# A change to a kernel

A Trainium2 kernel in raw Bass. Each change is traced through the code before it is run; then its result is given, and at the end why.

## The inputs

From the reference program:

~~~python
kernel_name = 'mk_seq_preln_d1_jaxref_r8_d4a0fb'
~~~

The reference program's inputs, by name, type and shape:

~~~text
L0_attn_x: float32 [2, 1024, 128]
L0_attn_Wq: float32 [512, 128]
L0_attn_Wk: float32 [512, 128]
L0_attn_Wv: float32 [1024, 128]
L0_attn_Wg: float32 [1024, 128]
L0_attn_Wo: float32 [128, 1024]
L0_attn_gn_weight: float32 [1024]
L0_attn_gn_bias: float32 [1024]
L0_ffn_centroids: float32 [8, 128]
L0_ffn_ln_g: float32 [8, 128]
L0_ffn_ln_b: float32 [8, 128]
L0_ffn_W1: float32 [8, 128, 512]
L0_ffn_b1: float32 [8, 512]
L0_ffn_W2: float32 [8, 512, 128]
L0_ffn_b2: float32 [8, 128]
~~~

## The kernel

This version passes the check below. Parts that the changes do not touch are left out, as marked.

~~~python
from contextlib import ExitStack
import numpy as np
import concourse.bass as bass
from concourse import mybir
F32 = mybir.dt.float32
F32R = mybir.dt.float32r
I32 = mybir.dt.int32
U32 = mybir.dt.uint32
ALU = mybir.AluOpType
ACT = mybir.ActivationFunctionType
AX = mybir.AxisListType
ds = bass.ds
P = 128
B, T, HID = 2, 1024, 128
H, D, V = 8, 64, 128
NC = T // P
HP = H // 2
E, F = 8, 512
FC = F // P
EPS = 1e-5
NTOK = B * T
# ... lines 22 to 28 stand in the diff
ROWS = E * NTOK + (SLOTS - NT) * P
GATE_BANKS = (1, 2, 3, 0)
W_PARTS = tuple(slice(512 * i, 512 * i + 512) for i in range(6))
# ... lines 32 to 37 left out
ROT = 2 * D
KEY = 3 * H * D // 2
C_ROT = _col(NC * ROT)
C_EPS = _col(NC * H)
C_KEY = _col(NC * KEY)
C_MASK = _col(P)
C_TRI = _col(P)
C_SLOT = _col(SLOTS)
C_SLOT_ROW = _col(SLOTS)
C_FIRST = _col(E)
C_STEP = _col(E * NT)
C_TOK = _col(NT)
C_ONES = _col(P)
C_ALL = _at
def constants():
# ... lines 53 to 72 left out
    c[:, C_STEP] = np.tile(P * np.arange(NT), E)
# ... lines 74 to 77 left out
def preln_retention_moe_kernel(nc, x_in, wqkvg_in, wo_in, gn_in, cen_in, lng_in, lnb_in,
                               w1_in, b1_in, w2_in, b2_in, const_in, out):
    ctx = ExitStack()
    with ctx:
        def sb(name, shape, dt=F32):
            return ctx.enter_context(nc.sbuf_tensor(name, shape, dt))
        def sem(name):
            return ctx.enter_context(nc.semaphore(name))
        bucket = nc.dram_tensor("bucket", (ROWS, ROW), F32, kind="Internal").ap()
        cst = sb("cst", [P, C_ALL])
# ... lines 88 to 104 left out
        rot_q = sb("rot_q", [P, B, 512])
# ... lines 106 to 110 left out
        state = sb("state", [P, B, HP * V])
# ... lines 112 to 133 left out
        bankA, bankB, bankC, bankD = [ctx.enter_context(nc.psum_tensor(f"bank{c}", [P, 512], F32)) for c in "ABCD"]
        ring = [bankA, bankD, bankB, bankC]
        bankU = [[ctx.enter_context(nc.psum_tensor(f"bankU{b}{par}", [P, 512], F32)) for par in range(2)] for b in range(B)]
        route = sb("route", [P, 128])
        best, first = [route[:, 2 * k:2 * k + 2] for k in range(2)]
# ... lines 139 to 142 left out
        chosen, before = [counts[:, k, :].bitcast(F32).rearrange("p (b e) -> p b e", b=B) for k in range(2)]
        tri_ones = sb("tri_ones", [P, 2, P], F32R)
        ntile, tile_end, zero8 = [route[0:1, 80 + 8 * k:88 + 8 * k] for k in range(3)]
        to_row = sb("to_row", [P, B], U32)
        to_row_6 = sb("to_row_6", [P, B], U32)
        rows_6 = rot_k[:, :, :, :].rearrange("p a b n -> p (a b n)")[:, 0:B * ROW].rearrange("p (b n) -> p b n", b=B)
        plan = rot_sin[0:1, :, :].rearrange("p a n -> p (a n)")
        over = plan[:, 0:E * NT].rearrange("p (e j) -> p e j", e=E)
        below = plan[:, 128:128 + LATE * E].rearrange("p (k e) -> p k e", e=E)
        below2 = plan[:, 320:320 + LATE * (E - 1)].rearrange("p (k e) -> p k e", e=E - 1)
        passed, begun, ahead, home = [plan[:, 512 + 32 * k:512 + 32 * k + LATE] for k in range(4)]
        expert_i = sb("expert_i", [1, SLOTS], I32)
        row_i = sb("row_i", [1, SLOTS], I32)
        early_end = route[0:1, 104:105 + E]
        early_done = route[0:1, 114:114 + E]
        left, step_back = [route[0:1, 52 + 8 * k:60 + 8 * k] for k in range(2)]
        late_row = plan[:, 704:704 + LATE]
        sgf = sg[:, :, :, :].rearrange("p a h n -> p (a h n)")
        erow = w_raw[:, 0:LOADS * ROW].rearrange("p (r n) -> p r n", r=LOADS)
        eout = sgf[:, 1024:1536].rearrange("p (r n) -> p r n", r=RING)
        resid = sgf[:, 1536:2048].rearrange("p (r n) -> p r n", r=RING)
        exT = sgf[:, 2048:2048 + 2 * P].rearrange("p (a t) -> p a t", a=2)
        hidT = sgf[:, 2560:3584].rearrange("p (a c t) -> p a c t", a=2, c=FC)
# ... lines 166 to 178 stand in the diff
        cos_t, sin_t = rot_t[:, :, 0:D], rot_t[:, :, D:ROT]
        key_t = cst[:, C_KEY].rearrange("p (n m) -> p n m", n=NC)
        kcos_t = key_t[:, :, 0:H * D // 2].rearrange("p n (h d) -> p n h d", h=H)
        ksin_t = key_t[:, :, H * D // 2:KEY]
        eps_t = cst[:, C_EPS].rearrange("p (n h) -> p n h", n=NC)
        mask_t = cst[:, C_MASK].unsqueeze(1).broadcast_to([P, HP, P])
# ... lines 185 to 220 left out
        fill_in = [sem(f"fill_in{n}") for n in range(NC)]
# ... lines 222 to 225 left out
        chosen_done, rank_mm, rank_read, to_row_done, id_done = (
            sem(n) for n in ("chosen_done", "rank_mm", "rank_read", "to_row_done", "id_done"))
        plan_done = sem("plan_done")
        e_in = [sem(f"e_in{i}") for i in range(LOADS)]
        e_out = [sem(f"e_out{i}") for i in range(RING)]
        totals_mm = sem("totals_mm")
# ... lines 232 to 239 stand in the diff
            sem(n) for n in ("early_y", "early_resid_done", "early_out_done", "early_stored"))
        block = ctx.enter_context(nc.Block())
        @block.sync
        def _(sp):
            def load_experts():
                sp.dma_start(w1[:, :], w1_in).then_inc(w1_in_sem, 16)
                sp.dma_start(w2[:, :, :, :], w2_in).then_inc(w2_in_sem, 16)
                sp.dma_start(b1[:, :], b1_in).then_inc(b_in[0], 16)
                sp.dma_start(b2_rep[:, :], b2_in.partition_broadcast(P)).then_inc(b_in[1], 16)
            def load_keys_table(n0, n1, done):
                cols = slice(C_KEY.start + n0 * KEY, C_KEY.start + n1 * KEY)
                sp.dma_start(cst[:, cols], const_in[:, cols]).then_inc(done, 16)
            x_rows = x_in.rearrange("b (n p) d -> p b n d", p=P)
            sp.dma_start(x_all[:, :, 0, :], x_rows[:, :, 0, :]).then_inc(x_in_sem[0], 16)
            for i, s in enumerate(W_PARTS):
                sp.dma_start(w_raw[:, s], wqkvg_in[:, s]).then_inc(w_in[i], 16)
                if i == 0:
                    sp.dma_start(cst[:, C_ID], const_in[:, C_ID]).then_inc(id_in, 16)
                elif i == 1:
                    sp.dma_start(x_all[:, :, 1, :], x_rows[:, :, 1, :]).then_inc(x_in_sem[1], 16)
                elif i == 3:
                    first = slice(C_ROT.start, C_ROT.start + ROT)
                    sp.dma_start(cst[:, first], const_in[:, first]).then_inc(c_in[0], 16)
                    load_keys_table(0, 1, c_in[0])
            rest = slice(C_ROT.start + ROT, C_EPS.stop)
            sp.dma_start(cst[:, rest], const_in[:, rest]).then_inc(k_in[0], 16)
            for b in range(B):
                sp.dma_start(x_all[:, b, 2:NC, :], x_rows[:, b, 2:NC, :]).then_inc(x_in_sem[2], 16)
            sp.dma_start(cst[:, C_MASK.start:C_ALL], const_in[:, C_MASK.start:C_ALL]).then_inc(c_in[1], 16)
            sp.dma_start(gn[:, :, :], gn_in).then_inc(small_in, 16)
            sp.dma_start(cen[:, :], cen_in).then_inc(small_in, 16)
            sp.dma_start(lng[:, :], lng_in).then_inc(small_in, 16)
            sp.dma_start(lnb[:, :], lnb_in).then_inc(small_in, 16)
            sp.dma_start(wo[:, :, :], wo_in).then_inc(wo_in_sem, 16)
            load_keys_table(1, 2, k_in[0])
            load_keys_table(2, NC, k_in[1])
            sp.wait_ge(filled, 1)
            blocks = bucket[0:E * NTOK, :].rearrange("(e n p r) c -> p e n (r c)", e=E, n=NC, p=P)
            fill_row = fill[:, :].unsqueeze(1)
            for n in range(NC):
                sp.dma_start(blocks[:, :, n, :], fill_row.broadcast_to([P, E, 2 * ROW])).then_inc(fill_in[n], 16)
            sp.dma_start(bucket[E * NTOK:ROWS, :].rearrange("(k p) c -> p k c", p=P),
                         fill_row[:, :, 0:ROW].broadcast_to([P, SLOTS - NT, ROW])).then_inc(fill_in[NC - 1], 16)
            load_experts()
            def first_row(g):
                return sp.value_load(row_i[0:1, g:g + 1], min_val=0, max_val=ROWS - P)
            def load_rows(g, r):
# ... lines 287 to 316 stand in the diff
            def link(ins):
                chain["n"] += 1
                ins.then_inc(pool_chain, 1)
                pool.wait_ge(pool_chain, chain["base"] + chain["n"])
# ... lines 321 to 328 left out
            def rstd_heads(n, b):
                pool.wait_ge(u_var, 2 * n + b + 1)
                link(rstd(rs_u[:, b, :], ve_u[:, b, :]))
                pool.tensor_tensor(nb_u[:, b, :], mean_u[:, b, :], rs_u[:, b, :], ALU.mult).then_inc(u_rstd, 1)
# ... lines 333 to 335 left out
            def gate(n, j):
                pool.wait_ge(za_done, 4 * n + j + 1)
                y = yT[:, 2 * j:2 * j + 2, :].rearrange("p h n -> p (h n)")
                pool.tensor_tensor(y, y, sg[:, ds(n % 2, 1), 2 * j:2 * j + 2, :].rearrange("p a h n -> p (a h n)"),
                                   ALU.mult).then_inc(y_done, 1)
            def name_rows(n, buf=rows):
                pool.tensor_copy(buf[:, :, 2 * HID:2 * HID + 1].rearrange("p b c -> p (b c)").bitcast(U32),
                                 cst[:, C_TOK][:, ds(n * B, B)]).then_inc(id_done, 1)
# ... lines 344 to 356 left out
            def add_rows(n, stored, buf=rows):
# ... lines 358 to 362 left out
                pool.tensor_tensor(buf[:, :, 0:HID], x2[:, :, :], z2[:, :, :], ALU.add).then_inc(rs_done, 1)
# ... lines 364 to 380 left out
                    rstd_tokens(n - 1)
                    add_rows(n - 1, n - 1 if prev2 else None)
# ... lines 383 to 388 stand in the diff
                                   ALU.add).then_inc(early_resid_done, 1)
            def last_step():
                n = NC - 1
                pool.wait_ge(early_plan, 1)
# ... lines 393 to 400 left out
                add_rows(n - 1, None, rows_6)
                pool.wait_ge(fill_in[n - 1], 16)
                rows_ready(n - 1)
                to_bucket(rows_6, to_row_6, pay_out_6)
                rstd_tokens(n)
                add_rows(n, n - 1)
# ... lines 407 to 413 stand in the diff
                    pool.wait_ge(x_var, i + 1)
                link(rstd(rs_x[:, c], ve_x[:, c]))
                pool.tensor_tensor(nb_x[:, c], mean_x[:, c], rs_x[:, c], ALU.mult).then_inc(x_nb, 1)
# ... lines 417 to 420 left out
            pool.tensor_tensor(w_lo[:, values], w_raw[:, values], w_hi[:, values].bitcast(F32), ALU.subtract).then_inc(v_lo_done, 1)
# ... lines 422 to 427 left out
            rstd_x(3, slice(4 * B, NT))
            for n in range(2, NC - 1):
                step(n, True, True)
            last_step()
            def store(rows_out, g):
                return pool.indirect_dma_start(out=out.rearrange("b t d -> (b t) d"), in_=rows_out, in_offset=None,
# ... lines 434 to 448 stand in the diff
        def _(act):
            def normalise_x(n):
# ... lines 451 to 453 left out
                for b in range(B):
                    a = act.activation(xn[:, b, :], x_all[:, b, ds(n, 1), :].rearrange("p a d -> p (a d)"), ACT.Identity,
                                       scale=rs_x[:, ds(n * B + b, 1)], bias=nb_x[:, ds(n * B + b, 1)])
                a.then_inc(xn_done, 1)
            def x_high(n):
                act.wait_ge(xT_mm, n + 1)
                act.activation(xT_hi[:, :, :].rearrange("p b t -> p (b t)"), bankU[0][1][:, 0:B * P], ACT.Copy).then_inc(xT_hi_done, 1)
# ... lines 461 to 494 left out
            def step(n, prev, next2):
# ... lines 496 to 506 left out
                if prev:
# ... lines 508 to 511 left out
                    copy_logits(n - 1, bankU[0][0])
                    copy_qk(n + 1, 0)
                copy_qk(n + 1, 1)
# ... lines 515 to 521 stand in the diff
                act.wait_ge(early_h, a + 1)
                if a >= 2:
                    act.wait_ge(early_y, a - 1)
                for c in range(FC):
                    ins = act.activation(early_hid[:, a % 2, c, :], early_h_bank[a % 2][:, c * P:(c + 1) * P], ACT.Relu,
                                         bias=b1[:, ds(e * FC + c, 1)])
                ins.then_inc(early_hid_done, 1)
            def last_step():
# ... lines 530 to 532 left out
                act.wait_ge(early_plan, 1)
                act.wait_ge(b_in[0], 16)
                experts = []
                for a in range(EARLY):
                    experts.append(act.value_load(expert_i[0:1, a:a + 1], min_val=0, max_val=E - 1))
                normalise_heads(n, 0, range(H)).then_inc(z_done, 1)
                copy_x2(n - 1, bankB)
                normalise_heads(n, 1, range(0, H, 2)).then_inc(z_done, 1)
# ... lines 541 to 553 stand in the diff
            for i, s in enumerate(W_PARTS):
                act.wait_ge(w_in[i], 16)
                act.activation(w_hi[:, s], w_raw[:, s], ACT.Copy).then_inc(w_hi_done, 1)
                if i == 0:
                    x_high(0)
                elif i == 3:
# ... lines 560 to 572 left out
            with act.Fori(2, NC - 2) as n:
                step(n, True, True)
            step(NC - 2, True, False)
            last_step()
            act.wait_ge(plan_done, 1)
            for w in (w1_in_sem, w2_in_sem):
# ... lines 579 to 585 stand in the diff
                               ACT.Copy).then_inc(w2_done, 1)
            fetch_weights(0)
            fetch_weights(1)
            for k in range(LATE - 2):
# ... lines 590 to 594 left out
        def _(pe):
# ... lines 596 to 599 left out
            def x_turn(n):
                pe.wait_ge(xn_done, n + 1)
                for b in range(B):
                    mm = pe.transpose(bankU[0][1][:, b * P:(b + 1) * P], xn[:, b, :], ident)
                mm.then_inc(xT_mm, 1)
# ... lines 605 to 612 left out
            def project_g(n, prev3):
                pe.wait_ge(xT_lo_done, n + 1)
                for j in range(4) if isinstance(n, int) and n == 0 else GATE_BANKS:
                    if isinstance(n, int) and n == 0:
                        pe.wait_ge(w_lo_done, j // 2 + 1)
                    else:
                        pe.wait_ge(rot_mul, 4 * n + j + 1)
                        if j == 0 and prev3:
                            pe.wait_ge(rank_read, n - 2)
                    for c in (2 * j, 2 * j + 1):
                        s = slice(c * P, (c + 1) * P)
                        mm = split3(ring[j][:, (c % 2) * 256:(c % 2) * 256 + 256], w_hi[:, s], w_lo[:, s],
                                    xT_hi[:, :, :].rearrange("p b t -> p (b t)"), xT_lo[:, :, :].rearrange("p b t -> p (b t)"))
                    mm.then_inc(g_mm, 1)
# ... lines 627 to 645 left out
            def turn_z(n, logits_read, has_x, pairs=range(4)):
# ... lines 647 to 649 left out
                for j in pairs:
# ... lines 651 to 654 left out
                    for h in (2 * j, 2 * j + 1):
                        for b in range(B):
                            c = (h % 2) * 256 + b * P
                            mm = pe.transpose(bankU[j // 2][j % 2][:, c:c + P], z[:, b, h * V:(h + 1) * V], ident)
                    mm.then_inc(zT_mm, 1)
            def turn_qk(n, odd):
                for i in range(4):
                    pe.wait_ge(rot_add, 4 * n + i + 1)
                    pe.wait_ge(v_low_done if i < 2 else v_high_done, 2 * n + i % 2 + 1)
                    for p in range(HP):
                        mm = pe.transpose(ring[i][:, p * P:(p + 1) * P], rotated_at(odd, i)[:, p * P:(p + 1) * P], ident)
                    mm.then_inc(qkT_mm, 1)
# ... lines 667 to 671 left out
            def scores(n, b):
                pe.wait_ge(qkT_done[b], 2 * n + 2)
                for h in range(H):
# ... lines 675 to 677 left out
                    mm = pe.matmul(ring[2 * b + par][:, p * P:(p + 1) * P], k, q, start=True, stop=True)
                    if h >= H - 2:
                        mm.then_inc(sc_mm, 1)
            def project_out_pair(n, j):
                pe.wait_ge(y_dve, j + 2)
                for h in (2 * j, 2 * j + 1):
                    for b in range(B):
                        mm = pe.matmul([bankC, bankU[0][0]][b][:, 0:HID], yT[:, h, b * P:(b + 1) * P], wo[:, h, :],
                                       start=(h == 0), stop=(h == H - 1))
                return mm
            def project_out(n, gates=4):
                pe.wait_ge(y_done, 4 * n + gates)
                for b in range(B):
                    for h in range(H):
                        mm = pe.matmul(bankA[:, b * HID:(b + 1) * HID], yT[:, h, b * P:(b + 1) * P], wo[:, h, :],
                                       start=(h == 0), stop=(h == H - 1))
                mm.then_inc(wo_mm, 1)
            def retain(n, b, prev):
# ... lines 696 to 707 left out
                for p in range(HP):
                    for par in range(2):
                        h = 2 * p + par
                        mm = pe.matmul(bankU[b][par][:, p * V:(p + 1) * V], prob[:, b, par, p * P:(p + 1) * P],
                                       v_sb[:, b, h * V:(h + 1) * V], start=not prev, stop=True, skip_group_check=True)
                mm.then_inc(u_mm, 1)
            def update_state(n, b, odd):
                pe.wait_ge(sg_done, 4 * n + 6 + b)
                for h in range(H):
                    par, p = h % 2, h // 2
                    mm = pe.matmul([bankB, bankC][b][par * D:(par + 1) * D, p * V:(p + 1) * V],
                                   rotated_at(odd, 2 * b + 1)[:, h * D:(h + 1) * D], v_sb[:, b, h * V:(h + 1) * V], start=True, stop=True)
                mm.then_inc(st_mm, 1)
            def turn_x2(n, bank):
                pe.wait_ge(x2_done, n + 1)
                for b in range(B):
                    mm = pe.transpose(bank[:, b * P:(b + 1) * P], x2[:, b, :], ident)
                mm.then_inc(x2T_mm, 1)
            def logits(n, bank):
                pe.wait_ge(x2T_done, n + 1)
                for b in range(B):
                    mm = pe.matmul(bank[:, 256 + b * E:256 + (b + 1) * E], x2T[:, b, :], centred[:, :], start=True, stop=True)
                mm.then_inc(lg_mm, 1)
# ... lines 731 to 757 left out
            def spare_matmuls(count, left=ident, right=cst[:, C_TRI]):
                for _ in range(count):
                    pe.matmul(bankD[:, 0:P], left, right, start=True, stop=True)
            def totals(o):
                for i, r in enumerate((before_r, chosen_r)):
                    mm = pe.matmul(o, tri_ones[:, 1, :], r[:, (B - 1) * E:B * E], start=(i == 0), stop=(i == 1))
                mm.then_inc(totals_mm, 1)
            def early_turn(a):
                pe.wait_ge(e_in[a], 16)
# ... lines 767 to 781 stand in the diff
                    pe.wait_ge(x2_done, NC)
# ... lines 783 to 793 stand in the diff
                n = NC - 1
                scores(n, 0)
# ... lines 796 to 799 left out
                totals(bankA[:, 256 + B * E:256 + B * E + E])
# ... lines 801 to 804 left out
                pe.wait_ge(rank_read, n - 1)
                pe.wait_ge(totals_read, 1)
# ... lines 807 to 809 left out
                spare_matmuls(2)
                turn_x2(n - 1, bankB)
                spare_matmuls(2)
                logits(n - 1, bankB)
# ... lines 814 to 839 stand in the diff
            pe.wait_ge(id_in, 16)
            x_turn(0)
            spare_matmuls(3, fill[:, 0:P], fill[:, 0:P])
# ... lines 843 to 849 left out
            pe.matmul(bankU[0][0][:, 256:256 + E], cst[:, C_ONES], cen[:, :], start=True, stop=True).then_inc(cen_mm, 1)
# ... lines 851 to 853 left out
            with pe.Fori(1, NC // 2 - 1) as m:
                for odd in range(2):
# ... lines 856 to 864 stand in the diff
                elif k == 1:
                    pe.wait_ge(early_out_done, 3)
                pe.transpose([bankA, bankB][k % 2][:, 0:P], erow[:, g % LOADS, HID:2 * HID], ident).then_inc(ezT_mm, 1)
            def first_layer(k):
                pe.wait_ge(w1_done, k + 1)
                pe.wait_ge(exT_done, k + 1)
# ... lines 871 to 877 stand in the diff
                    mm = pe.matmul(bankU[0][k % 2][:, c * P:(c + 1) * P], w1_cur[:, k % 2, c * P:(c + 1) * P], exT[:, k % 2, :],
                                   start=True, stop=True)
                mm.then_inc(h_mm, 1)
            def second_layer(k):
                pe.wait_ge(w2_done, k + 1)
                last = k == LATE - 1
                if not last:
                    pe.wait_ge(hid_done, k + 1)
# ... lines 886 to 902 stand in the diff
                    turn_rows(k + 2)
                if k >= 1:
                    second_layer(k - 1)
            second_layer(LATE - 1)
        @block.vector
        def _(eng):
            chain = {"base": 0, "n": 0}
            def link(ins):
                chain["n"] += 1
                ins.then_inc(dve, 1)
                eng.wait_ge(dve, chain["base"] + chain["n"])
# ... lines 914 to 920 left out
            def x_low(n):
                eng.wait_ge(xT_hi_done, n + 1)
                eng.tensor_tensor(xT_lo[:, :, :].rearrange("p b t -> p (b t)"), bankU[0][1][:, 0:B * P],
                                  xT_hi[:, :, :].rearrange("p b t -> p (b t)").bitcast(F32), ALU.subtract).then_inc(xT_lo_done, 1)
            def rotate(n, i):
# ... lines 926 to 937 left out
                eng.tensor_tensor(rot_sin[:, i % 2, :].rearrange("p (h s d) -> p h s d", h=H, s=2), src[:, :, ::-1, :], sin,
                                  ALU.mult).then_inc(rot_mul, 1)
            def head_stats(n, b):
# ... lines 941 to 945 left out
                eng.scalar_tensor_tensor(out=ve_u[:, b, :], in0=tmp_u[1], scalar=1.0 / V,
                                         in1=eps_t[:, ds(n, 1), :].rearrange("p a h -> p (a h)"),
                                         op0=ALU.mult, op1=ALU.add).then_inc(u_var, 1)
            def gate(n, j):
                eng.wait_ge(za_done, 4 * n + j + 1)
                y = yT[:, 2 * j:2 * j + 2, :].rearrange("p h n -> p (h n)")
                eng.tensor_tensor(y, y, sg[:, n % 2, 2 * j:2 * j + 2, :].rearrange("p h n -> p (h n)"), ALU.mult).then_inc(y_dve, 1)
# ... lines 953 to 958 left out
            def state_add(n, b, has_prev):
                eng.wait_ge(st_mm, 2 * n + b + 1)
                bank = [bankB, bankC][b]
                if has_prev:
                    ins = eng.tensor_tensor(state[:, b, :], bank[:, :], state[:, b, :], ALU.add)
# ... lines 964 to 975 left out
            def place_tokens(n, bank, stored=0, at=0, place=to_row):
# ... lines 977 to 980 left out
                for b in range(B):
                    ins = eng.scalar_tensor_tensor(out=placed[:, b, :], in0=bank[:, at + b * E:at + (b + 1) * E], scalar=home_row[:, b:b + 1],
                                                   in1=chosen[:, b, :], op0=ALU.add, op1=ALU.mult)
                ins.then_inc(rank_read, 1)
                eng.wait_ge(rank_read, n + 1)
# ... lines 986 to 1003 left out
            def token_stats(n):
# ... lines 1005 to 1010 left out
                eng.tensor_scalar(ve_z[:, B:2 * B], tmp_z[1], (1.0 + EPS) / P, EPS * EPS, ALU.mult, ALU.add).then_inc(z_var, 1)
            def add_residual(n):
                eng.wait_ge(wo_mm, n + 1)
                eng.tensor_tensor(x2[:, :, :], x_all[:, :, ds(n, 1), :].rearrange("p b a d -> p b (a d)"),
                                  bankA[:, 0:B * HID].rearrange("p (b d) -> p b d", b=B), ALU.add).then_inc(x2_done, 1)
            def add_last_residual(n):
# ... lines 1017 to 1019 left out
                for b in range(B):
                    ins = eng.tensor_tensor(x2[:, b, :], x_all[:, b, n, :], [bankC, bankU[0][0]][b][:, 0:HID], ALU.add)
# ... lines 1022 to 1027 left out
            def scale_rows(n, stored, buf=rows):
                if stored is not None:
                    for b in range(B):
                        eng.wait_ge(pay_out[b], 16 * stored)
                eng.wait_ge(z_rstd, n + 1)
                for b in range(B):
                    ins = eng.tensor_scalar(buf[:, b, HID:2 * HID], x2[:, b, :], mean_z[:, b:b + 1], rs_row[:, b:b + 1], ALU.add, ALU.mult)
                ins.then_inc(rn_done, 1)
            def step(n, prev2, prev, next2):
# ... lines 1037 to 1047 left out
                if prev and not prev2:
                    merge_x(slice(4 * B, NT)).then_inc(x_late_var, 1)
# ... lines 1050 to 1069 left out
            def plan_early(total):
                full = plan[:, 0:E * (NT - 2 * B)].rearrange("p (e j) -> p e j", e=E)
                eng.wait_ge(totals_mm, 1)
                eng.wait_ge(rank_mm, NC - 2)
                eng.tensor_tensor(full, total.unsqueeze(2).broadcast_to([1, E, NT - 2 * B]),
                                  cst[0:1, C_STEP].rearrange("p (e j) -> p e j", e=E)[:, :, 1:NT - 2 * B + 1],
                                  ALU.is_ge).then_inc(totals_read, 1)
                eng.wait_ge(totals_read, 1)
# ... lines 1078 to 1081 left out
                under, under2 = below[:, 0:EARLY, :], below2[:, 0:EARLY, :]
# ... lines 1083 to 1085 left out
                link(eng.tensor_reduce(passed[:, 0:EARLY], under, AX.X, ALU.add))
                link(eng.tensor_reduce(begun[:, 0:EARLY], under2, AX.X, ALU.add))
                link(eng.scalar_tensor_tensor(out=ahead[:, 0:EARLY], in0=begun[:, 0:EARLY], scalar=-float(P),
                                              in1=cst[0:1, C_SLOT_ROW][:, 0:EARLY], op0=ALU.mult, op1=ALU.add))
                eng.scalar_tensor_tensor(out=row_i[:, 0:EARLY], in0=passed[:, 0:EARLY], scalar=float(NTOK), in1=ahead[:, 0:EARLY],
                                         op0=ALU.mult, op1=ALU.add)
# ... lines 1092 to 1097 stand in the diff
                eng.tensor_tensor(early_out[:, a, :], early_y_bank[a][:, 0:HID], early_resid[:, a, :], ALU.add).then_inc(early_out_done, 1)
            def last_step():
                n = NC - 1
                mask_scores(n, range(3))
                plan_early(bankA[0:1, 256 + B * E:256 + B * E + E])
                place_tokens(n - 2, bankA, at=256)
# ... lines 1104 to 1107 left out
                add_residual(n - 1)
                token_stats(n - 1)
                normalise_heads(n, 1, range(1, H, 2))
# ... lines 1111 to 1127 stand in the diff
                        ins = eng.bn_stats(st_x[:, n * B + b, :], x_all[:, b, n, :])
                return ins
            def merge_x(c):
                merge_stats(st_x[:, c, :], mean_x[:, c], [t[:, c] for t in tmp_x])
                return eng.tensor_scalar(ve_x[:, c], tmp_x[1][:, c], 1.0 / P, EPS, ALU.mult, ALU.add)
# ... lines 1133 to 1144 left out
            for i, s in enumerate(W_PARTS[0:4]):
                eng.wait_ge(w_hi_done, i + 1)
                eng.tensor_tensor(w_lo[:, s], w_raw[:, s], w_hi[:, s].bitcast(F32), ALU.subtract).then_inc(w_lo_done, 1)
# ... lines 1148 to 1153 left out
            for i in range(4):
                rotate(0, i)
                if i == 0:
                    eng.wait_ge(w_hi_done, 6)
                    eng.tensor_tensor(w_lo[:, W_PARTS[5]], w_raw[:, W_PARTS[5]], w_hi[:, W_PARTS[5]].bitcast(F32),
                                      ALU.subtract).then_inc(w_lo_done, 1)
# ... lines 1160 to 1162 left out
            eng.scalar_tensor_tensor(out=centred[:, :], in0=bankU[0][0][:, 256:256 + E], scalar=-1.0 / HID, in1=cen[:, :],
                                     op0=ALU.mult, op1=ALU.add).then_inc(cen_done, 1)
# ... lines 1165 to 1173 left out
            with eng.Fori(2, NC - 2) as n:
                chain.update(base=(n - 2) * links + base, n=0)
                step(n, True, True, True)
                assert chain["n"] == links, chain["n"]
# ... lines 1178 to 1187 stand in the diff
            link(eng.tensor_tensor_scan(tile_end, left, zero8, 0.0, ALU.add, ALU.add))
            link(eng.tensor_tensor(below, tile_end.unsqueeze(1).broadcast_to([1, LATE, E]),
                                   cst[0:1, C_SLOT][:, 0:LATE].unsqueeze(2).broadcast_to([1, LATE, E]), ALU.is_le))
            eng.tensor_tensor(below2, below[:, :, 0:E - 1], step_back[:, 0:E - 1].unsqueeze(1).broadcast_to([1, LATE, E - 1]), ALU.mult)
            link(eng.tensor_reduce(passed, below, AX.X, ALU.add))
# ... lines 1193 to 1206 stand in the diff
                if k >= RING:
                    eng.wait_ge(eo_done, k - 3)
                eng.wait_ge(e_in[g % LOADS], 16 * (g // LOADS + 1))
                eng.tensor_tensor(resid[:, k % RING, :], erow[:, g % LOADS, 0:HID], b2_rep[:, ds(e * HID, HID)],
                                  ALU.add).then_inc(resid_done, 1)
            def hidden(k):
# ... lines 1213 to 1223 left out
                if k < LATE - 1:
                    ins.then_inc(hid_done, 1)
            def finish(k):
                eng.wait_ge(y_mm, k + 1)
                eng.wait_ge(resid_done, k + 1)
# ... lines 1229 to 1241 stand in the diff
def kernel(L0_attn_x, L0_attn_Wq, L0_attn_Wk, L0_attn_Wv, L0_attn_Wg, L0_attn_Wo, L0_attn_gn_weight, L0_attn_gn_bias,
           L0_ffn_centroids, L0_ffn_ln_g, L0_ffn_ln_b, L0_ffn_W1, L0_ffn_b1, L0_ffn_W2, L0_ffn_b2):
# ... lines 1244 to 1268 left out
~~~

## The check

Each version is built for the chip and then run in the instruction-level simulator with its race detector on. The run must end, and the outputs must be finite and agree with the reference within bounds. A version can fail by a data race, a semaphore race, a deadlock, NaN or inf, wrong values, a read of memory that it has not written, or a refusal by the build. The simulator fills memory that was never written with NaN and refuses most reads of bytes that still belong to an earlier tile.

## Change 1, to the kernel above

~~~diff
--- before.py
+++ after.py
@@ -22,7 +22,9 @@
 NT = NTOK // P
 SLOTS = NT + E - 1
 EARLY = NT - 2 * B - (E - 1)
-LATE = SLOTS - EARLY
+MID = B
+AHEAD = EARLY + MID
+LATE = SLOTS - AHEAD
 RING = 4
 LOADS = 11
 ROW = 2 * HID + 8
@@ -166,13 +168,14 @@
         w1_cur = qkT[:, 0:2, :]
         w2_cur = v_sb[:, :, :].rearrange("p b (r n) -> p (b r) n", n=F)
         b1_cur = sb("b1_cur", [P, RING, FC])
-        early_w = cst[:, C_KEY.start:C_KEY.start + 2 * EARLY * F].rearrange("p (i a n) -> p i a n", i=2, a=EARLY)
-        early_xT = state[:, :, :].rearrange("p b n -> p (b n)")[:, 0:EARLY * P].rearrange("p (a t) -> p a t", a=EARLY)
-        early_resid = rot_q[:, :, :].rearrange("p b n -> p (b n)")[:, 0:EARLY * HID].rearrange("p (a d) -> p a d", a=EARLY)
+        early_at = [C_KEY.start + 2 * F * a for a in range(EARLY + 1)] + [C_ROT.start]
+        early_w = [cst[:, c:c + 2 * F].rearrange("p (i n) -> p i n", i=2) for c in early_at]
+        early_xT = state[:, :, :].rearrange("p b n -> p (b n)")[:, 0:AHEAD * P].rearrange("p (a t) -> p a t", a=AHEAD)
+        early_resid = rot_q[:, :, :].rearrange("p b n -> p (b n)")[:, 0:AHEAD * HID].rearrange("p (a d) -> p a d", a=AHEAD)
         prob_flat = prob[:, :, :, :].rearrange("p b r n -> p (b r n)")
         early_hid = prob_flat[:, 0:2 * F].rearrange("p (a c t) -> p a c t", a=2, c=FC)
-        early_out = prob_flat[:, 2 * F:2 * F + EARLY * HID].rearrange("p (a d) -> p a d", a=EARLY)
-        early_y_bank = [bankU[1][1], bankU[0][0], bankB, bankC, bankU[1][1]]
+        early_out = prob_flat[:, 2 * F:2 * F + AHEAD * HID].rearrange("p (a d) -> p a d", a=AHEAD)
+        early_y_bank = [bankU[1][1], bankU[0][0], bankB, bankC, bankU[1][1], bankC, bankU[1][1]]
         early_h_bank = [bankU[0][1], bankU[1][0]]
         ident = cst[:, C_ID]
         rot_t = cst[:, C_ROT].rearrange("p (n d) -> p n d", n=NC)
@@ -232,8 +235,8 @@
         ezT_mm, exT_done, w1_done, w2_done, h_mm, hid_part, hid_done = (
             sem(n) for n in ("ezT_mm", "exT_done", "w1_done", "w2_done", "h_mm", "hid_part", "hid_done"))
         y_mm, eo_done, resid_done = (sem(n) for n in ("y_mm", "eo_done", "resid_done"))
-        early_plan, totals_read = sem("early_plan"), sem("totals_read")
-        early_w_in = [sem(f"early_w_in{a}") for a in range(EARLY)]
+        early_plan, mid_plan, totals_read = sem("early_plan"), sem("mid_plan"), sem("totals_read")
+        early_w_in = [sem(f"early_w_in{a}") for a in range(AHEAD)]
         early_zT, early_xT_done, early_h, early_hid_done = (
             sem(n) for n in ("early_zT", "early_xT_done", "early_h", "early_hid_done"))
         early_y, early_resid_done, early_out_done, early_stored = (
@@ -287,30 +290,35 @@
                 sp.dma_start(erow[:, g % LOADS, :], bucket[ds(r, P), :]).then_inc(e_in[g % LOADS], 16)
             def load_early_weights(a):
                 e = sp.value_load(expert_i[0:1, a:a + 1], min_val=0, max_val=E - 1)
-                sp.dma_start(early_w[:, 0, a, :], w1_in[:, ds(e * F, F)]).then_inc(early_w_in[a], 16)
-                sp.dma_start(early_w[:, 1, a, :], w2_in.rearrange("p e c d -> p (e c d)")[:, ds(e * F, F)]).then_inc(early_w_in[a], 16)
+                sp.dma_start(early_w[a][:, 0, :], w1_in[:, ds(e * F, F)]).then_inc(early_w_in[a], 16)
+                sp.dma_start(early_w[a][:, 1, :], w2_in.rearrange("p e c d -> p (e c d)")[:, ds(e * F, F)]).then_inc(early_w_in[a], 16)
             sp.wait_ge(early_plan, 1)
-            load_early_weights(0)
-            load_early_weights(1)
+            for a in range(EARLY):
+                load_early_weights(a)
             first = [first_row(g) for g in range(EARLY)]
             for b in range(B):
                 sp.wait_ge(pay_out[b], 16 * (NC - 2))
             for g in range(EARLY):
                 load_rows(g, first[g])
-            for a in range(2, EARLY):
+            sp.wait_ge(mid_plan, 1)
+            for a in range(EARLY, AHEAD):
                 load_early_weights(a)
-            sp.wait_ge(plan_done, 1)
-            first = [first_row(EARLY)]
+            first = [first_row(g) for g in range(EARLY, AHEAD)]
             for b in range(B):
                 sp.wait_ge(pay_out_6[b], 16)
+            for g in range(EARLY, AHEAD):
+                load_rows(g, first[g - EARLY])
+            sp.wait_ge(plan_done, 1)
+            first = [first_row(AHEAD)]
+            for b in range(B):
                 sp.wait_ge(pay_out[b], 16 * (NC - 1))
-            for g in range(EARLY, SLOTS):
-                k = g - LOADS - EARLY
+            for g in range(AHEAD, SLOTS):
+                k = g - LOADS - AHEAD
                 if k >= 0:
                     sp.wait_ge(e_out[k % RING], 16 * (k // RING + 1))
                 elif g == LOADS:
-                    sp.wait_ge(early_stored, 16 * EARLY)
-                load_rows(g, first[0] if g == EARLY else first_row(g))
+                    sp.wait_ge(early_stored, 16 * AHEAD)
+                load_rows(g, first[0] if g == AHEAD else first_row(g))
         @block.gpsimd
         def _(pool):
             chain = {"base": 0, "n": 0}
@@ -383,6 +391,8 @@
             def early_rows(a):
                 if a == 0:
                     pool.wait_ge(b_in[1], 16)
+                elif a == EARLY:
+                    pool.wait_ge(mid_plan, 1)
                 e = pool.value_load(expert_i[0:1, a:a + 1], min_val=0, max_val=E - 1)
                 pool.wait_ge(e_in[a], 16)
                 pool.tensor_tensor(early_resid[:, a, :], erow[:, a, 0:HID], b2_rep[:, ds(e * HID, HID)],
@@ -407,7 +417,7 @@
                 pool.wait_ge(fill_in[n], 32)
                 rows_ready(n)
                 to_bucket()
-                for a in range(EARLY):
+                for a in range(AHEAD):
                     early_rows(a)
             def rstd_x(i, c):
                 if i < 3:
@@ -434,15 +444,15 @@
                                                out_offset=bass.IndirectOffsetOnAxis(
                                                    ap=erow[:, g % LOADS, 2 * HID:2 * HID + 1].bitcast(U32), axis=0),
                                                bounds_check=last_token, oob_is_err=False)
-            for a in range(EARLY):
+            for a in range(AHEAD):
                 pool.wait_ge(early_out_done, a + 1)
                 store(early_out[:, a, :], a).then_inc(early_stored, 16)
             for k in range(LATE):
-                g = EARLY + k
+                g = AHEAD + k
                 pool.wait_ge(eo_done, k + 1)
                 pool.wait_ge(e_in[g % LOADS], 16 * (g // LOADS + 1))
                 store(eout[:, k % RING, :], g).then_inc(e_out[k % RING], 16)
-            pool.wait_ge(early_stored, 16 * EARLY)
+            pool.wait_ge(early_stored, 16 * AHEAD)
             for j in range(RING):
                 pool.wait_ge(e_out[j], 16 * len(range(j, LATE, RING)))
         @block.scalar
@@ -515,7 +525,7 @@
                 if not prev:
                     x_high(n + 2)
             def early_input(a, e):
-                act.wait_ge(early_zT, max(a + 1, 4))
+                act.wait_ge(early_zT, a + 1)
                 act.activation(early_xT[:, a, :], bankD[:, (a % 4) * P:(a % 4 + 1) * P], ACT.Identity,
                                scale=lng[:, ds(e, 1)], bias=lnb[:, ds(e, 1)]).then_inc(early_xT_done, 1)
             def early_hidden(a, e):
@@ -541,13 +551,22 @@
                 copy_logits(n - 1, bankB)
                 for j in range(4):
                     weigh_heads(n, j)
+                early_input(0, experts[0])
                 copy_x2(n, bankB)
+                early_input(1, experts[1])
                 copy_logits(n, bankB)
-                for a in range(4):
+                for a in range(2, 4):
                     early_input(a, experts[a])
                 early_hidden(0, experts[0])
                 early_input(4, experts[4])
-                for a in range(1, EARLY):
+                early_hidden(1, experts[1])
+                act.wait_ge(mid_plan, 1)
+                for a in range(EARLY, AHEAD):
+                    experts.append(act.value_load(expert_i[0:1, a:a + 1], min_val=0, max_val=E - 1))
+                early_hidden(2, experts[2])
+                for a in range(3, AHEAD):
+                    if a + 2 < AHEAD:
+                        early_input(a + 2, experts[a + 2])
                     early_hidden(a, experts[a])
             act.wait_ge(pool_init, 2)
             act.activation(b1_cur[:, 0, :], half_row[:, 0:FC], ACT.Silu)
@@ -579,7 +598,7 @@
                 act.wait_ge(w, 16)
             def fetch_weights(k):
                 j = k % RING
-                e = act.value_load(expert_i[0:1, EARLY + k:EARLY + k + 1], min_val=0, max_val=E - 1)
+                e = act.value_load(expert_i[0:1, AHEAD + k:AHEAD + k + 1], min_val=0, max_val=E - 1)
                 act.activation(w1_cur[:, j % 2, :], w1[:, ds(e * F, F)], ACT.Copy)
                 act.activation(b1_cur[:, j, :], b1[:, ds(e * FC, FC)], ACT.Copy).then_inc(w1_done, 1)
                 act.activation(w2_cur[:, j, :], w2[:, :, :, :].rearrange("p e c d -> p (e c d)")[:, ds(e * F, F)],
@@ -767,15 +786,16 @@
                 if a >= 4:
                     pe.wait_ge(early_xT_done, 4)
                 pe.transpose(bankD[:, (a % 4) * P:(a % 4 + 1) * P], erow[:, a, HID:2 * HID], ident).then_inc(early_zT, 1)
-            def early_first(a):
+            def early_first(a, blocks=range(FC)):
                 pe.wait_ge(early_w_in[a], 32)
                 pe.wait_ge(early_xT_done, a + 1)
                 if a >= 2:
                     pe.wait_ge(early_hid_done, a - 1)
-                for c in range(FC):
-                    mm = pe.matmul(early_h_bank[a % 2][:, c * P:(c + 1) * P], early_w[:, 0, a, c * P:(c + 1) * P], early_xT[:, a, :],
+                for c in blocks:
+                    mm = pe.matmul(early_h_bank[a % 2][:, c * P:(c + 1) * P], early_w[a][:, 0, c * P:(c + 1) * P], early_xT[:, a, :],
                                    start=True, stop=True)
-                mm.then_inc(early_h, 1)
+                    if c == FC - 1:
+                        mm.then_inc(early_h, 1)
             def early_second(a):
                 pe.wait_ge(early_hid_done, a + 1)
                 if a == 1:
@@ -783,11 +803,11 @@
                 elif a == 2:
                     pe.wait_ge(lg_done, NC)
                 elif a == 3:
-                    pe.wait_ge(totals_read, 2)
-                elif a == 4:
-                    pe.wait_ge(early_out_done, 1)
+                    pe.wait_ge(totals_read, 3)
+                elif a >= 4:
+                    pe.wait_ge(early_out_done, [1, 4, 5][a - 4])
                 for c in range(FC):
-                    mm = pe.matmul(early_y_bank[a][:, 0:HID], early_hid[:, a % 2, c, :], early_w[:, 1, a, c * HID:(c + 1) * HID],
+                    mm = pe.matmul(early_y_bank[a][:, 0:HID], early_hid[:, a % 2, c, :], early_w[a][:, 1, c * HID:(c + 1) * HID],
                                    start=(c == 0), stop=(c == FC - 1))
                 mm.then_inc(early_y, 1)
             def last_step():
@@ -814,26 +834,26 @@
                 spare_matmuls(4)
                 turn_z(n, n - 1, False)
                 rank_tokens(n - 1, bankA)
+                totals(bankA[:, 256:256 + E])
                 for j in range(4):
                     mm = project_out_pair(n, j)
                 mm.then_inc(wo_mm, 1)
-                spare_matmuls(2)
+                for a in range(2):
+                    early_turn(a)
                 pe.wait_ge(lg_done, n)
                 turn_x2(n, bankB)
-                for a in range(2):
-                    early_turn(a)
+                early_first(0, range(0, 2))
                 logits(n, bankB)
+                early_first(0, range(2, FC))
                 for a in range(2, 4):
                     early_turn(a)
-                early_first(0)
+                early_first(1)
                 rank_tokens(n, bankA)
                 totals(bankC[:, 0:E])
-                early_first(1)
                 early_turn(4)
                 early_second(0)
                 for a in range(1, EARLY):
-                    if a + 1 < EARLY:
-                        early_first(a + 1)
+                    early_first(a + 1) if a + 1 < EARLY else early_turn(EARLY)
                     early_second(a)
             pe.wait_ge(filled, 1)
             spare_matmuls(10, fill[:, 0:P], fill[:, 0:P])
@@ -856,9 +876,10 @@
                     step(2 * m + odd, odd, True, True, True)
             step(NC - 2, 0, True, True, False)
             last_step()
-            pe.wait_ge(rank_read, NC)
             def turn_rows(k):
-                g = EARLY + k
+                g = AHEAD + k
+                if k == 0:
+                    pe.wait_ge(rank_read, NC)
                 pe.wait_ge(e_in[g % LOADS], 16 * (g // LOADS + 1))
                 if k >= 2:
                     pe.wait_ge(exT_done, k - 1)
@@ -871,7 +892,7 @@
                 if k >= 2:
                     pe.wait_ge(hid_done, k - 1)
                 elif k == 1:
-                    pe.wait_ge(early_hid_done, EARLY)
+                    pe.wait_ge(early_hid_done, AHEAD)
                 else:
                     pe.wait_ge(early_out_done, 2)
                 for c in range(FC):
@@ -886,17 +907,22 @@
                 if k >= 2:
                     pe.wait_ge(eo_done, k - 1)
                 elif k == 1:
-                    pe.wait_ge(early_out_done, EARLY)
+                    pe.wait_ge(early_out_done, AHEAD)
                 else:
-                    pe.wait_ge(early_hid_done, 4)
+                    pe.wait_ge(early_hid_done, 6)
                 for c in range(FC):
                     if last:
                         pe.wait_ge(hid_part, c + 1)
                     mm = pe.matmul(bankU[1][k % 2][:, 0:HID], hidT[:, k % 2, c, :], w2_cur[:, k % RING, c * HID:(c + 1) * HID],
                                    start=(c == 0), stop=(c == FC - 1))
                 mm.then_inc(y_mm, 1)
+            early_first(5)
+            early_turn(6)
+            early_first(6)
             turn_rows(0)
+            early_second(5)
             turn_rows(1)
+            early_second(6)
             for k in range(LATE):
                 first_layer(k)
                 if k + 2 < LATE:
@@ -1092,6 +1118,37 @@
                 eng.tensor_copy(expert_i[:, 0:EARLY], passed[:, 0:EARLY]).then_inc(early_plan, 1)
                 eng.scalar_tensor_tensor(out=late_row, in0=early_done[:, 0:1].broadcast_to([1, LATE]), scalar=float(P),
                                          in1=cst[0:1, C_SLOT_ROW][:, 0:LATE], op0=ALU.mult, op1=ALU.add)
+            def mid_blocks():
+                full = plan[:, 0:E * (NT - B)].rearrange("p (e j) -> p e j", e=E)
+                eng.wait_ge(totals_mm, 2)
+                eng.tensor_tensor(full, bankA[0:1, 256:256 + E].unsqueeze(2).broadcast_to([1, E, NT - B]),
+                                  cst[0:1, C_STEP].rearrange("p (e j) -> p e j", e=E)[:, :, 1:NT - B + 1],
+                                  ALU.is_ge).then_inc(totals_read, 1)
+                eng.wait_ge(totals_read, 2)
+                link(eng.tensor_reduce(ntile, full, AX.X, ALU.add))
+            def mid_ends():
+                eng.tensor_tensor(step_back[:, 0:E - 1], ntile[:, 0:E - 1], early_done[:, 1:E], ALU.subtract)
+                link(eng.tensor_tensor(left, ntile, early_done, ALU.subtract))
+                link(eng.tensor_tensor_scan(tile_end, left, zero8, 0.0, ALU.add, ALU.add))
+            def mid_passed():
+                under, under2 = below[:, 0:MID, :], below2[:, 0:MID, :]
+                link(eng.tensor_tensor(under, tile_end.unsqueeze(1).broadcast_to([1, MID, E]),
+                                       cst[0:1, C_SLOT][:, 0:MID].unsqueeze(2).broadcast_to([1, MID, E]), ALU.is_le))
+                eng.tensor_tensor(under2, under[:, :, 0:E - 1], step_back[:, 0:E - 1].unsqueeze(1).broadcast_to([1, MID, E - 1]), ALU.mult)
+                link(eng.tensor_reduce(passed[:, 0:MID], under, AX.X, ALU.add))
+                link(eng.tensor_reduce(begun[:, 0:MID], under2, AX.X, ALU.add))
+            def plan_mid():
+                eng.tensor_copy(expert_i[:, EARLY:AHEAD], passed[:, 0:MID])
+                link(eng.scalar_tensor_tensor(out=ahead[:, 0:MID], in0=begun[:, 0:MID], scalar=-float(P),
+                                              in1=late_row[:, 0:MID], op0=ALU.mult, op1=ALU.add))
+                eng.scalar_tensor_tensor(out=row_i[:, EARLY:AHEAD], in0=passed[:, 0:MID], scalar=float(NTOK), in1=ahead[:, 0:MID],
+                                         op0=ALU.mult, op1=ALU.add).then_inc(mid_plan, 1)
+            def blocks_done():
+                link(eng.tensor_scalar(early_end[:, 1:E + 1], tile_end, float(MID), None, ALU.min))
+                link(eng.tensor_tensor(left, early_end[:, 1:E + 1], early_end[:, 0:E], ALU.subtract))
+                link(eng.tensor_tensor(early_done, early_done, left, ALU.add))
+                eng.scalar_tensor_tensor(out=late_row, in0=early_done[:, 0:1].broadcast_to([1, LATE]), scalar=float(P),
+                                         in1=cst[0:1, C_SLOT_ROW][:, 0:LATE], op0=ALU.mult, op1=ALU.add)
             def finish_early(a):
                 eng.wait_ge(early_y, a + 1)
                 eng.wait_ge(early_resid_done, a + 1)
@@ -1111,17 +1168,22 @@
                 normalise_tokens(n - 1)
                 choose(n - 1)
                 gate(n, 0)
+                mid_blocks()
                 gate(n, 1)
-                scale_rows(n - 1, None, rows_6)
+                mid_ends()
                 gate(n, 2)
                 gate(n, 3)
+                scale_rows(n - 1, None, rows_6)
                 place_tokens(n - 1, bankA, place=to_row_6)
+                mid_passed()
                 add_last_residual(n)
                 token_stats(n)
+                plan_mid()
                 choose(n)
                 normalise_tokens(n)
                 scale_rows(n, n - 1)
                 place_tokens(n, bankA, n - 1)
+                blocks_done()
             def x_chunk_stats(n0, n1):
                 for n in range(n0, n1):
                     for b in range(B):
@@ -1178,10 +1240,10 @@
             chain.update(base=(NC - 4) * links + base, n=0)
             step(NC - 2, True, True, False)
             last_step()
-            eng.wait_ge(totals_mm, 2)
+            eng.wait_ge(totals_mm, 3)
             eng.tensor_tensor(over, bankC[0:1, 0:E].unsqueeze(2).broadcast_to([1, E, NT]),
                               cst[0:1, C_STEP].rearrange("p (e j) -> p e j", e=E), ALU.is_gt).then_inc(totals_read, 1)
-            eng.wait_ge(totals_read, 2)
+            eng.wait_ge(totals_read, 3)
             link(eng.tensor_reduce(ntile, over, AX.X, ALU.add))
             eng.tensor_tensor(step_back[:, 0:E - 1], ntile[:, 0:E - 1], early_done[:, 1:E], ALU.subtract)
             link(eng.tensor_tensor(left, ntile, early_done, ALU.subtract))
@@ -1193,14 +1255,17 @@
             eng.tensor_reduce(begun, below2, AX.X, ALU.add)
             link(eng.tensor_scalar(home, passed, float(E - 1), float(NTOK), ALU.min, ALU.mult))
             link(eng.scalar_tensor_tensor(out=ahead, in0=begun, scalar=-float(P), in1=late_row, op0=ALU.mult, op1=ALU.add))
-            link(eng.tensor_tensor(row_i[:, EARLY:SLOTS], ahead, home, ALU.add))
-            eng.tensor_scalar(expert_i[:, EARLY:SLOTS], passed, float(E - 1), None, ALU.min).then_inc(plan_done, 1)
+            link(eng.tensor_tensor(row_i[:, AHEAD:SLOTS], ahead, home, ALU.add))
+            eng.tensor_scalar(expert_i[:, AHEAD:SLOTS], passed, float(E - 1), None, ALU.min).then_inc(plan_done, 1)
+            def late_expert(k):
+                return eng.value_load(expert_i[0:1, AHEAD + k:AHEAD + k + 1], min_val=0, max_val=E - 1)
+            eng.wait_ge(plan_done, 1)
+            late_experts = [late_expert(k) for k in range(2)]
             for a in range(EARLY):
                 finish_early(a)
             eng.wait_ge(b_in[1], 16)
-            def take_rows(k):
-                g = EARLY + k
-                e = eng.value_load(expert_i[0:1, g:g + 1], min_val=0, max_val=E - 1)
+            def take_rows(k, e):
+                g = AHEAD + k
                 eng.wait_ge(ezT_mm, k + 1)
                 eng.tensor_scalar(exT[:, k % 2, :], [bankA, bankB][k % 2][:, 0:P], lng[:, ds(e, 1)], lnb[:, ds(e, 1)],
                                   ALU.mult, ALU.add).then_inc(exT_done, 1)
@@ -1229,13 +1294,13 @@
                 if k >= RING:
                     eng.wait_ge(e_out[k % RING], 16 * (k // RING))
                 eng.tensor_tensor(eout[:, k % RING, :], bankU[1][k % 2][:, 0:HID], resid[:, k % RING, :], ALU.add).then_inc(eo_done, 1)
-            eng.wait_ge(plan_done, 1)
             for k in range(2):
-                take_rows(k)
+                take_rows(k, late_experts[k])
+                finish_early(EARLY + k)
             for k in range(LATE):
                 hidden(k)
                 if k + 2 < LATE:
-                    take_rows(k + 2)
+                    take_rows(k + 2, late_expert(k + 2))
                 if 1 <= k < LATE - 1:
                     finish(k - 1)
             finish(LATE - 1)
~~~

### Trace

1. The hunks in order.
   - Constants: `MID = B` = 2. NT = 16, SLOTS = 23, EARLY = 5, so AHEAD = 7 and LATE = 16 (was 18).
   - Views: `early_w` becomes seven pieces of `cst`. `early_xT`, `early_resid` and `early_out` grow to seven tiles, and `early_y_bank` gets bankC and bankU[1][1].
   - Semaphores: `mid_plan` is new and `early_w_in` has seven.
   - SP: five early weight loads, then two mid ones, then the late rows.
   - Pool: `early_rows` and the stores run to 7.
   - ACT: `early_input` waits for `a + 1` instead of `max(a + 1, 4)`. The last step interleaves inputs and hiddens up to tile 6, and `fetch_weights` uses AHEAD.
   - PE: `early_first` takes blocks, `early_second` waits change, a `totals` into bankA is added, turns move, and tiles 5 and 6 finish after `last_step`.
   - DVE: mid planning functions are added, totals counts rise to 3, late experts are loaded early, and two `finish_early` calls are interleaved.

2. Sizes. C_KEY holds 8 * 768 = 6144 columns. Pieces 0..5 of 1024 end exactly at 6144. C_ROT holds 8 * 128 = 1024, so piece 6 fits exactly. `state` has 1024 columns against 896. `rot_q` has 1024 against 896. `prob_flat` has 2048 and `early_out` ends at 1024 + 896 = 1920. All views are inside their tensors.

3. Could weight loads overwrite rotation tables still in use? The five early loads follow `early_plan`. In the DVE's last step `mask_scores(n, range(3))` precedes `plan_early`. Scores for step 7 wait for `qkT_done`, and `turn_qk` waits for `rot_add` on all four parts, so rotation 7 is finished. The mid loads come later still.

4. Row slots on SP. g = 7..10 take fresh slots of the eleven. At g = 11, `early_stored` >= 112 frees slots 0..6. At g = 18, k = 0 waits `e_out[0]` >= 16, the store of g = 7, whose slot is 7. At g = 22, k = 4 waits `e_out[0]` >= 32, the store of g = 11 in slot 0. The slots line up.

5. `totals` into bankA columns 256:264 follows `rank_tokens(n - 1, bankA)`. `mid_blocks` waits `totals_mm` >= 2 and reads there. The final total waits 3, and there are three `totals` calls. `totals_read` goes 1, 2, 3, and `early_second(3)` waits 3 before writing bankC. The counts agree.

6. `early_input` and bankD. PE issues `early_turn(0)` and `early_turn(1)`, both into bankD. ACT may start `early_input(0)` at `early_zT` >= 1. Does anything hold `early_turn(1)` until ACT has read? It waits `e_in[1]` only; the `early_xT_done` wait is for `a >= 4`. The columns differ (0:128 against 128:256), but the Trainium skill's PSUM page says two engines on one bank and quadrant collide whatever the address. `early_input(1)` against `early_turn(2)` is similar: PE has then waited for `early_xT_done` >= 1 only. The overlap depends on timing, and whether the detector marks a different-column pair is not shown. This stays a possible B.

7. Now the order of ACT and PE over tiles 2..5. ACT in the new last step:
   - inputs 0, 1, 2, 3
   - `early_hidden(0)`, `early_input(4)`, `early_hidden(1)`
   - wait `mid_plan`, then `early_hidden(2)`
   - loop a = 3: `if a + 2 < AHEAD` is 5 < 7, so `early_input(5)` is issued, then `early_hidden(3)`.
   `early_input(5)` begins with `act.wait_ge(early_zT, a + 1)`, which is `early_zT` >= 6. At that point `early_hid_done` is 3 (hiddens 0, 1, 2).

8. Who makes `early_zT` reach 6? Each `early_turn` adds 1. PE in `last_step` issues turns 0, 1, 2, 3 and 4, giving 5. The sixth is `early_turn(EARLY)` in `early_first(a + 1) if a + 1 < EARLY else early_turn(EARLY)`. By hand for a in 1..4:
   - a = 1: `early_first(2)`, `early_second(1)`
   - a = 2: `early_first(3)`, `early_second(2)`
   - a = 3: `early_first(4)`, `early_second(3)`
   - a = 4: `early_turn(5)`, `early_second(4)`
   So `early_turn(5)` stands behind `early_second(3)` on the PE queue.

9. What does `early_second(3)` need? `pe.wait_ge(early_hid_done, a + 1)` is `early_hid_done` >= 4. The fourth increment is the `ins.then_inc(early_hid_done, 1)` of `early_hidden(3)`, which stands on ACT behind `early_input(5)`. The circle is: ACT waits for `early_zT` 6, which needs PE past `early_second(3)`, which needs `early_hid_done` 4, which needs ACT past that wait.

10. Is there another source for either semaphore? `early_hid_done` is incremented only in `early_hidden` and `early_zT` only in `early_turn` among the printed lines. Could the PE pull the transpose ahead? The tensor engine page lets only LDWEIGHTS move ahead of matmuls; the explicit semaphore wait sits in the PE's stream, and a transpose is itself a matmul. Does PE get as far as `early_second(3)`? `early_first(4)` needs `early_hid_done` >= 3 and `early_xT_done` >= 5, both met. `early_second(2)` needs `early_hid_done` 3, met. So PE arrives and stops there.

11. Does the loop parity in ACT rescue this? A tile-5 input placed after `early_hidden(3)` would be harmless, but the printed loop body has the input first. `experts[5]` exists by then, and the branch is taken, since 5 < 7. The circle is independent of data and timing.

12. The remaining places. `early_second(5)` on bankC waits `early_out_done` 4, and (6) on bankU[1][1] waits 5; both match the last reader. `second_layer(0)` on bankU[1][0] waits `early_hid_done` 6, which covers tile 5. `second_layer(1)` waits `early_out_done` 7. On DVE, `take_rows(0)`, `finish_early(5)`, `take_rows(1)`, `finish_early(6)` agree with PE's turn 0, second 5, turn 1, second 6. These add no fault, though they would not be reached.

13. Weighing. Two faults remain: a possible same-bank overlap on bankD that depends on timing and on the detector's granularity, and a circular wait between ACT and PE that holds on every schedule. The certain one ranks first. The run is expected to stop with ACT at `early_zT` >= 6 and PE at `early_hid_done` >= 4.

Verdict before the run: it deadlocks (chance of passing: 3 in 100).

### Result

The version failed with a data race.

~~~text
PsumBankConflict: PSUM bank conflict (core 0): Activation READ(bankD) and the earlier PE WRITE(bankD) both use PSUM bank 3, partitions 0-31, and nothing orders them: the earlier instruction is PE instruction #1334 and engine Activation is only synchronized with PE instructions through #1333.
Prior Instruction I-3600 :  PE Matmult wait:S[e_in1]>=16 out=[dt.float32@bankD_set+128:[[512, 128], [1, 128]]] in=[dt.float32@cst_set:[[7942, 128], [1, 128]], dt.float32@w_raw_set+392:[[3072, 128], [1, 128]]] start_tensor_calc=True stop_tensor_calc=True is_transpose=True tile_size=(128, 128) tile_position=(0, 0)  update:S[early_zT]++1
Current Instruction I-1520 : ACT Activation out=[dt.float32@state_set:[[1024, 128], [1, 128]]] in=[dt.float32@bankD_set:[[512, 128], [1, 128]], dt.float32@lnb_set:R[Activation_tmp_1516][[8, 128], [1, 1]], dt.float32@lng_set:R[Activation_tmp_1518][[8, 128], [1, 1]], 0] func=ActivationFunctionType.Identity  update:S[early_xT_done]++1
~~~

## Trying a fix

Step 6 found it: PE #1334 is `early_turn(1)`, at `bankD_set+128`; ACT's `early_input(0)` at `bankD_set` is ordered only through #1333. Whole bankD batches need waits in both directions, later turns included. The circle of steps 7 to 9, repeated for tile 6, needs `early_hidden(a)` first.

~~~diff
--- before.py
+++ after.py
@@ -526,5 +526,5 @@
                     x_high(n + 2)
             def early_input(a, e):
-                act.wait_ge(early_zT, a + 1)
+                act.wait_ge(early_zT, max(a + 1, 2 if a < 2 else 4))
                 act.activation(early_xT[:, a, :], bankD[:, (a % 4) * P:(a % 4 + 1) * P], ACT.Identity,
                                scale=lng[:, ds(e, 1)], bias=lnb[:, ds(e, 1)]).then_inc(early_xT_done, 1)
@@ -566,7 +566,7 @@
                 early_hidden(2, experts[2])
                 for a in range(3, AHEAD):
+                    early_hidden(a, experts[a])
                     if a + 2 < AHEAD:
                         early_input(a + 2, experts[a + 2])
-                    early_hidden(a, experts[a])
             act.wait_ge(pool_init, 2)
             act.activation(b1_cur[:, 0, :], half_row[:, 0:FC], ACT.Silu)
@@ -784,6 +784,6 @@
             def early_turn(a):
                 pe.wait_ge(e_in[a], 16)
-                if a >= 4:
-                    pe.wait_ge(early_xT_done, 4)
+                if a >= 2:
+                    pe.wait_ge(early_xT_done, a if a >= 4 else 2)
                 pe.transpose(bankD[:, (a % 4) * P:(a % 4 + 1) * P], erow[:, a, HID:2 * HID], ident).then_inc(early_zT, 1)
             def early_first(a, blocks=range(FC)):
~~~

Turns 0 and 1 finish before inputs 0 and 1, turns 2 and 3 follow both inputs, and turns 4, 5 and 6 each wait for all earlier inputs. Every bankD pair is ordered. With `early_hidden(3)` and `early_hidden(4)` ahead of inputs 5 and 6, PE can reach `early_turn(5)` and `early_turn(6)`. The semaphore totals stay the same. The main risk is an ordering fault in a left-out line that the first stop hid. Chance of passing: 80 in 100.

The patched version passed the check.

The run confirms that waits between the bankD batches and the new ACT order pass together; no hunk was tested alone, and the patched version was not run on a chip. It cures the fault by ordering the pairs, not by moving tiles to another bank: input 0 now waits for turn 1, and turn 2 for input 1. "later turns included" asks for more new waits than are needed: `early_first(4)` and `early_first(5)`, with `pe.wait_ge(early_xT_done, a + 1)`, already ordered turns 5 and 6, so their raised waits are redundant.

## Why change 1 failed

The deciding rule is in the message and the Trainium skill's PSUM page: two engines may not use one bank and quadrant at once, whatever the columns. In the kernel before, the wait for 4 held every input until all four turns were done, and turn 4 waited for `early_xT_done` 4. On a chip nothing keeps the two apart; by that page an overlap raises `PSUM_COLLISION` and the reader mostly gets wrong data (not run).

The trace in hindsight. Step 6 found the exact pair and then filed it as "a possible B" because the overlap "depends on timing" and the detector's handling of different columns "is not shown". The check fails a version for a data race, and ordering decides that, not timing.

Step 13 therefore ranked the faults wrongly. The unordered read comes well before `early_input(5)`, so it is met first. Step 6 also missed `early_input(2)`, released at `early_zT` 3, against `early_turn(3)`.

The circle of steps 7 to 11 stands on recount, but no run reached it.

To carry over. When a wait that let one engine finish all its writes to a PSUM bank is lowered to a per-tile count, check each read against the writer's next write to that bank in the same 32-partition quadrant, whatever the columns. If no wait, direct or through a chain of waits, orders the pair, count it as a fault at the place where it is first met, ahead of a later deadlock.
